# A change to a kernel

A Trainium2 kernel in Tile. Each change is traced through the code before it is run; then its result is given, and at the end why.

## The kernel

This version passes the check below. Parts that the changes do not touch are left out, as marked.

~~~python
from collections import defaultdict
from contextlib import ExitStack
import concourse.bass as bass
import concourse.tile as tile
from concourse import mybir
from concourse._compat import with_exitstack
F32 = mybir.dt.float32
U32 = mybir.dt.uint32
I32 = mybir.dt.int32
AF = mybir.ActivationFunctionType
ALU = mybir.AluOpType
AX = mybir.AxisListType
PSUM = bass.MemoryType.PSUM
DRAM = bass.MemoryType.DRAM
B, T, C = 32, 128, 144
KH = C // 2
CM, CR = 128, 16
NH, HD = 16, 9
FF = 4 * C
NFC = 5
SHARED = 8
NPC = 9
MLP_COLS = NFC * (128 + 128 + C)
PAIR_COLS = NPC * (256 + C)
D = 64
E = 4
G = 4
NG = B // G
EPS = 1e-6
SCALE = HD**-0.5
THETA = 2.0
NSQ = 18
NSQ1 = 4
KP = 80
NB2 = B // 2
SH_A, SH_M, SC_A, SC_M = range(4)
MODC = 4 * (CM + 32)
SLOT = 16
ONE = HD
RSQRT = 0x5F3759DF
TINY = 2.0**-60
MASKED = 2.0**90
ROWS = (0, 2, 1, 3)
K_ID, K_MASK, K_TRI, K_UNIT, K_SU, K_I2, K_SGN = 0, 128, 130, 194, 258, 402, 546
K_THR = K_SGN + D
K_WTS = K_THR + 2 * NSQ
K_ONES = K_WTS + 2 * NSQ
K_END = K_ONES + D
@with_exitstack
def tile_kernel(ctx: ExitStack, tc: tile.TileContext, a: dict, out: bass.AP):
    nc = tc.nc
    ctx.enter_context(tc.manual_schedule())
    const = ctx.enter_context(tc.tile_pool(name="const", bufs=1))
    small = ctx.enter_context(tc.tile_pool(name="small", bufs=4))
    work = ctx.enter_context(tc.tile_pool(name="work", bufs=2))
    dram = ctx.enter_context(tc.tile_pool(name="dram", bufs=1, space=DRAM))
    ps_o = ctx.enter_context(tc.tile_pool(name="ps_o", bufs=1, space=PSUM))
    ps_m = ctx.enter_context(tc.tile_pool(name="ps_m", bufs=7, space=PSUM))
    def bank(shape, name):
        n = 1
        for s in shape[1:]:
            n *= s
        t = ps_m.tile([128, 512], F32, tag="m", name=name)
        v = t[: shape[0], :n]
        if len(shape) == 3:
            v = v.rearrange("p (a b) -> p a b", b=shape[2])
        elif len(shape) == 4:
            v = v.rearrange("p (a b c) -> p a b c", b=shape[2], c=shape[3])
        return v
    cst = const.tile([128, K_END], F32, name="cst")
    ident = cst[:, K_ID : K_ID + 128]
    rmask = cst[:, K_MASK : K_MASK + 2]
    x_sb = const.tile([128, B, C], F32, name="x_sb")
    def load_x(g):
        nc.sync.dma_start(
            x_sb[:, g * G : (g + 1) * G, :],
            a["x"][g * G : (g + 1) * G].rearrange("b t c -> t b c"),
        )
    def load(pool, name, q=None):
        t = pool.tile(list(a[name].shape), F32, name=name)
        (q or nc.sync).dma_start(t, a[name])
        return t
    mlps = const.tile([128, MLP_COLS + 2048], F32, name="mlps")
    hid = const.tile([128, NPC, G, T], F32, name="hid")
    prep = ExitStack()
    pp = prep.enter_context(tc.tile_pool(name="prep", bufs=1))
    pq = prep.enter_context(tc.tile_pool(name="prep_qr", bufs=1))
    pe = prep.enter_context(tc.tile_pool(name="prep_expm", bufs=1))
    pw34 = pe.tile([128, 2, NB2, D], F32, name="pow34")
    def mat(name, tag=None):
        tag = tag or name
        if tag in ("pow1", "pow2"):
            at0 = MLP_COLS + 1024 * (tag == "pow2")
            return mlps[:, at0 : at0 + 1024].rearrange("p (b d) -> p b d", d=D)
        if tag in ("pow3", "pow4"):
            return pw34[:, int(tag == "pow4")]
        if tag in ("hi", "even_lo"):
            at0 = 4 + 2 * (tag == "hi")
            t = hid[:, at0 : at0 + 2].rearrange("p a i t -> p (a i t)")
            return t.rearrange("p (b d) -> p b d", d=D)
        return pe.tile([128, NB2, D], F32, tag=tag, name=name)
    def load_wmod(l, tags):
        w = []
        for k, tag in enumerate(tags):
            t = mat(f"{l}_wmod{k}", tag).rearrange("p b d -> p (b d)")[:KP, : MODC + 2 * C]
            nc.sync.dma_start(t, a[f"{l}_wmod"][:, k, :])
            w.append(t)
        return w
    cond = pp.tile([B, C], F32, name="cond")
    at = pp.tile([128, C + D], F32, name="at")
# ... lines 111 to 116 left out
    gqk = const.tile([128, 2], F32, name="gqk")
# ... lines 118 to 122 left out
    def load_attn(pool, l, q=None):
        p = Block()
        for k in ("wqk", "wqkR", "wv", "wvR", "wproj"):
            setattr(p, k, load(pool, f"{l}_{k}", q))
        return p
    def views(t, n1, n2):
        p = Block()
        p.w1, p.w1R = t[:, : n1 * 128], t[:, n1 * 128 : n1 * 256]
        p.w2 = t[:, n1 * 256 : n1 * 256 + n2 * C].rearrange("p (m c) -> p m c", c=C)
        return p
    def load_mlp(l, at0):
        t = mlps[:, at0 : at0 + MLP_COLS]
        nc.sync.dma_start(t, a[f"{l}_mlp"])
        MLPS.append(views(t, NFC, NFC))
    MLPS = []
# ... lines 138 to 142 left out
    NI = 8
    w4s = []
    def load_W4(c):
        wt = mat(f"wt{c}", ("pow3", "pow4", "even_lo", "odd_lo")[c % 4])[:KP]
        wt = wt.rearrange("p (k i) d -> p k i d", k=2)
        nc.sync.dma_start(wt, a["W4"][:, :, c * NI : (c + 1) * NI, :])
        w4s.append(wt)
# ... lines 150 to 153 left out
    neghalf = const.tile([128, 8], F32, name="neghalf")
    nc.vector.memset(neghalf, -0.5)
    half = const.tile([128, 1], F32, name="half")
    nc.vector.memset(half, 0.5)
    before = const.tile([128, E, E], F32, name="before")
# ... lines 159 to 163 left out
    def ring(shape, name, n, fill):
        bufs = []
        for i in range(n):
            t = const.tile(shape, F32, name=f"{name}{i}")
            fill(t)
            bufs.append(t)
        state = {"i": 0}
        def take():
            state["i"] += 1
            return bufs[(state["i"] - 1) % n]
        return take
    def zeros(t):
        nc.gpsimd.memset(t, 0.0)
    def fill_v(t):
        nc.gpsimd.memset(t, 0.0)
        tv = t.rearrange("p (q r) s -> p q r s", r=2)
        for r in range(2):
            nc.gpsimd.memset(tv[:, :, r, r * SLOT + ONE : r * SLOT + ONE + 1], 1.0)
    def fill_qk(t):
        nc.gpsimd.memset(t, 0.0)
        for i in range(2):
            nc.gpsimd.memset(t[:, 16 + 8 * i : 24 + 8 * i, ONE + i : ONE + i + 1], 1.0)
    nc.gpsimd.memset(hid[:, SHARED], 0.0)
    nc.gpsimd.memset(hid[64:65, SHARED], 1.0)
    take_xr = ring([128, 128], "xr", 7, zeros)
    take_nm = ring([128, 128], "nm", 2, zeros)
    take_qk = ring([128, 32, SLOT], "qkn", 2, fill_qk)
    take_v = ring([128, 2 * NH, 32], "vaug", 2, fill_v)
    cs = pp.tile([B, 2, KH + 1], F32, name="cs")
    nc.vector.memset(cs[:, :, KH : KH + 1], 1.0)
    nc.scalar.activation(cs[:, :, :KH], cond.rearrange("b (k p) -> b k p", p=KH), AF.Silu)
    csT = pp.tile([KH + 1, 2, B], F32, name="csT")
    pst = bank([KH + 1, 2, B], "ps_cs")
    for k in range(2):
        nc.tensor.transpose(pst[:, k, :], cs[:, k, :], ident[:B, :B])
    nc.vector.tensor_copy(csT, pst)
    def rows4(i):
        return slice(32 * i, 32 * i + 32)
    gates = dram.tile([3, 2, B * C], F32, name="gates")
    modM, modR = [], []
    def modulations(n):
        w = w_mods[n]
        mm = const.tile([128, 4, B], F32, name=f"modM{n}")
        mr = const.tile([128, 4, B], F32, name=f"modR{n}")
        ps = bank([128, 8, B], f"ps_mod{n}")
        for c in range(8):
            at0 = (c % 4) * (CM + 32)
            for r in range(1 if c < 4 else 4):
                m, at1 = (CM, at0) if c < 4 else (32, at0 + CM)
                for k in range(2):
                    rows = slice(0, KH + k)
                    nc.tensor.matmul(
                        ps[32 * r : 32 * r + m, c, :], w[k][rows, at1 : at1 + m], csT[rows, k, :],
                        start=k == 0, stop=k == 1,
                    )
        nc.vector.tensor_copy(mm[:, :2, :], ps[:, :2, :])
        nc.vector.tensor_scalar_add(mm[:, 2:, :], ps[:, 2:4, :], 1.0)
        nc.vector.tensor_copy(mr[:, :2, :], ps[:, 4:6, :])
        nc.vector.tensor_scalar_add(mr[:, 2:, :], ps[:, 6:8, :], 1.0)
        modM.append(mm)
        modR.append(mr)
    def layer_gates(n):
        w = w_mods[n]
        psg = bank([B, 2, C], f"ps_gate{n}")
        for c in range(2):
            for k in range(2):
                rows = slice(0, KH + k)
                nc.tensor.matmul(
                    psg[:, c, :], csT[rows, k, :], w[k][rows, MODC + c * C : MODC + (c + 1) * C],
                    start=k == 0, stop=k == 1,
                )
        gsb = pp.tile([B, 2 * C], F32, tag="gsb", name=f"gsb{n}")
        nc.scalar.copy(gsb, psg.rearrange("b n c -> b (n c)"))
        for c in range(2):
            nc.sync.dma_start(
                gates[n, c].rearrange("(b c) -> b c", c=C), gsb[:, c * C : (c + 1) * C]
            )
    def load_gates(layer, g, n):
        t = work.tile([128, G, C], F32, tag=f"gates{n}", name=f"gates_{layer}_{g}_{n}")
        nc.sync.dma_start(
            t.rearrange("p b c -> p (b c)"),
            gates[layer, n, g * G * C : (g + 1) * G * C].partition_broadcast(128),
        )
        return t
    uT = const.tile([128, C], F32, name="uT")
    uM = const.tile([128, D], F32, name="uM")
    uR = const.tile([128, D], F32, name="uR")
    rotU = const.tile([128, NB2, C], F32, name="rotU")
    qr_rest = 3 * D
    def prep_qr():
        ala = pq.tile([128, D], F32, name="ala")
        tri = cst[:, K_TRI : K_TRI + D]
        for j in range(D):
            n = C - j
            cols = slice(j, C + j + 1)
            ps = bank([128, C + 1], f"ps_qr{j}")
            nc.tensor.matmul(
                ps, ident[:, j : j + 1].to_broadcast([128, 128]), at[:, cols], start=True, stop=True
            )
            row = small.tile([128, C + 1], F32, tag="qrr", name=f"qrr{j}", bufs=2)
            s = small.tile([128, 8], F32, tag="qr", name=f"qr{j}")
# ... lines 265 to 267 left out
            junk = small.tile([128, C + 1], F32, tag="qrj", name=f"qrj{j}", bufs=2)
            junk2 = small.tile([128, C + 1], F32, tag="qrk", name=f"qrk{j}", bufs=1)
# ... lines 270 to 289 left out
        v = pq.tile([D, C], F32, name="v")
        nc.vector.tensor_tensor(v, at[:D, :C], cst[:D, K_SU : K_SU + C], ALU.mult)
        dg = pq.tile([D, D], F32, name="dg")
        nc.vector.scalar_tensor_tensor(dg, at[:D, :D], TINY, ala[:D], ALU.add, ALU.add)
        nc.vector.tensor_tensor(dg, dg, idd, ALU.mult)
        ss = pq.tile([D, 1], F32, name="ss")
        junk = small.tile([128, C + 1], F32, tag="qrj", name="qrj_end", bufs=2)
        nc.vector.scalar_tensor_tensor(junk[:D, :C], v, 1.0, v, ALU.mult, ALU.mult, accum_out=ss)
        sgn = pq.tile([D, 1], F32, name="sgn")
# ... lines 299 to 303 left out
        ps = bank([D, D], "ps_yr")
        nc.tensor.matmul(ps, ident[D:, D:], at[D:, :D], start=True, stop=True)
        y = pq.tile([D, D], F32, name="y")
        nc.scalar.copy(y, ps)
        yield
        ps = bank([128, C + 1], "ps_uT")
        for h in range(2):
            rows = slice(h * D, (h + 1) * D)
            nc.tensor.matmul(ps[rows, :C], y, v, start=True, stop=True)
            nc.tensor.matmul(ps[rows, C:], idd, sgn, start=True, stop=True)
        sgns = pq.tile([128, 1], F32, name="sgns")
        nc.vector.tensor_copy(sgns, ps[:, C:])
        nc.vector.tensor_tensor(uT, cst[:, K_I2 : K_I2 + C], ps[:, :C], ALU.add)
        nc.vector.tensor_scalar(uT, uT, sgns, None, ALU.mult)
        ur = pq.tile([D, 128], F32, name="ur")
        nc.vector.memset(ur, 0.0)
        nc.vector.tensor_copy(ur[:, :CR], uT[:D, CM:])
        yield
        yield
        ps = bank([128, 2, D], "ps_u")
        nc.tensor.transpose(ps[:, 0, :], uT[:D, :CM], idd)
        nc.tensor.transpose(ps[:, 1, :], ur, idd)
        nc.vector.tensor_copy(uM, ps[:, 0, :])
        nc.vector.tensor_copy(uR, ps[:, 1, :])
    def prep_expm():
        for n in (1, 2):
            modulations(n)
            layer_gates(n)
            yield
        sgn = pe.tile([128, D], F32, name="sgn")
        nc.vector.tensor_scalar(sgn, cst[:, K_SGN : K_SGN + D], 2.0, 1.0, ALU.mult, ALU.add)
        am = mat("am")
        i2b = cst[:, K_I2 : K_I2 + D].unsqueeze(1).to_broadcast([128, NB2, D])
        raw = mat("raw", "hi").rearrange("p b d -> p (b d)")
        halves = ident.rearrange("p (c g h i) -> p h c g i", c=4, h=2, i=2)
        for t in range(2):
            ps = bank([128, 512], f"ps_a{t}")
# ... lines 341 to 369 left out
        rs_ = pe.tile([128, NB2], F32, name="rowsum")
        nc.vector.tensor_reduce(rs_, am, AX.X, ALU.add, apply_absolute_value=True)
        yield
        ps = bank([NB2, 2, D], "ps_norm")
        nc.tensor.transpose(ps.rearrange("b h d -> b (h d)"), rs_, ident)
        norm = pe.tile([NB2, 2], F32, name="norm")
# ... lines 376 to 379 left out
        used = pe.tile([NB2, 2, NSQ], F32, name="used")
        vals = pe.tile([NB2, 2, NSQ + 1], F32, name="vals")
# ... lines 382 to 401 left out
        ps = bank([128, NB2, NSQ + 1], "ps_vals")
# ... lines 403 to 407 left out
        more = pe.tile([1, 1], mybir.dt.int32, name="more")
        nc.vector.tensor_reduce(more, psm, AX.X, ALU.max)
        step = pe.tile([128, NB2, NSQ + 1], F32, name="step")
# ... lines 411 to 417 left out
        def product(ps, lhs, rhs, c):
            for b in range(NB4):
                for h in range(2):
                    rows = slice(h * D, (h + 1) * D)
                    nc.tensor.matmul(
                        ps[rows, b * D : (b + 1) * D],
                        lhs[rows, c * NB4 + b, :], rhs[rows, c * NB4 + b, :],
                        start=True, stop=True,
                    )
        def products(lhs, rhs, name, take):
            for c in range(2):
                ps = bank([128, 512], f"{name}_{c}")
                product(ps, lhs, rhs, c)
                take(
                    slice(c * NB4, (c + 1) * NB4), ps.rearrange("p (b d) -> p b d", d=D)
                )
                yield
# ... lines 435 to 458 left out
        def sum_and_difference(bs, ps):
            nc.vector.tensor_tensor(rot[:, bs, :], even[:, bs, :], ps, ALU.add)
            nc.vector.tensor_tensor(rotT[:, bs, :], even[:, bs, :], ps, ALU.subtract)
# ... lines 462 to 479 left out
        def square(t):
            mask = step[:, :, t : t + 1].bitcast(U32).to_broadcast([128, NB2, D])
            for c in range(2):
                bs = slice(c * NB4, (c + 1) * NB4)
                pss = []
                for n, (x, y) in enumerate(((rotT, rot), (rot, rotT))):
                    ps = bank([128, 512], f"ps_sq{t}_{c}_{n}")
                    product(ps, x, y, c)
                    pss.append(ps.rearrange("p (b d) -> p b d", d=D))
                nc.vector.copy_predicated(rot[:, bs, :], mask[:, bs, :], pss[0])
                nc.vector.copy_predicated(rotT[:, bs, :], mask[:, bs, :], pss[1])
                yield
# ... lines 492 to 501 left out
    def prep_rot(rotT):
        for b in range(0, NB2, 2):
            ps = bank([128, 2, C], f"ps_ru{b}")
            for i in range(2):
                for h in range(2):
                    rows = slice(h * D, (h + 1) * D)
                    nc.tensor.matmul(
                        ps[rows, i, :], rotT[rows, b + i, :], uT[rows, :], start=True, stop=True
                    )
            nc.scalar.copy(rotU[:, b : b + 2, :], ps)
            yield
    PARAMS = {0: L0}
    st = defaultdict(dict)
    gr = defaultdict(dict)
    def of(s):
        layer, b = divmod(s, B)
        return layer, b, (layer, b // G), b % G
    def ln_stats(pairs):
        n = len(pairs)
        name = "_".join(f"{kind}{s}" for s, kind in pairs)
        mv = small.tile([128, n, 2], F32, tag="mv", name=f"mv_{name}")
        for k, (s, kind) in reversed(list(enumerate(pairs))):
            bs = small.tile([128, 6], F32, tag="st", name=f"st_{kind}_{s}")
            nc.vector.bn_stats(bs, x_sb[:, of(s)[1], :])
            nc.vector.bn_aggr(mv[:, k, :], bs)
        rs = small.tile([128, 2, n], F32, tag="rs", name=f"rs_{name}")
        nc.gpsimd.tensor_scalar(rs[:, 0, :], mv[:, :, 1], 1.0, EPS, ALU.mult, ALU.add)
        nc.gpsimd.tensor_tensor(rs[:, 0, :], rs[:, 0, :], neghalf[:, :n], ALU.pow)
        nc.gpsimd.tensor_scalar(rs[:, 1, :], mv[:, :, 0], -1.0, 0.0, ALU.mult, ALU.add)
        for k, (s, kind) in enumerate(pairs):
            b = of(s)[1]
            minus, r = rs[:, 1, k : k + 1], rs[:, 0, k : k + 1]
            xh = work.tile([128, CM], F32, tag="xh", name=f"xh_{kind}_{s}", bufs=3)
            nc.gpsimd.tensor_scalar(xh, x_sb[:, b, :CM], minus, r, ALU.add, ALU.mult)
            xr = take_xr()
            nc.gpsimd.tensor_scalar(
                xr.rearrange("p (k c) -> p k c", k=4)[:, :, :CR],
                x_sb[:, b, CM:].unsqueeze(1).to_broadcast([128, 4, CR]),
                minus, r, ALU.add, ALU.mult,
            )
            st[s][f"xh_{kind}"], st[s][f"xr_{kind}"] = xh, xr
    def ln_T(s, kind):
        layer, b, g, i = of(s)
        if i == 0:
            for k in ("hM", "hR"):
                gr[g][f"{k}_{kind}"] = work.tile(
                    [128, G, T], F32, tag=f"{k}_{kind}", name=f"{k}_{kind}_{s}"
                )
        sh, sc = (SH_A, SC_A) if kind == "a" else (SH_M, SC_M)
        ps = bank([128, 2, T], f"ps_hT_{kind}_{s}")
        nc.tensor.transpose(ps[:, 0, :], st[s].pop(f"xh_{kind}"), ident)
        nc.tensor.transpose(ps[:, 1, :], st[s].pop(f"xr_{kind}"), ident)
        for k, m in (("hM", modM[layer]), ("hR", modR[layer])):
            nc.scalar.activation(
                gr[g][f"{k}_{kind}"][:, i, :], ps[:, k == "hR", :], AF.Identity,
                bias=m[:, sh, b : b + 1], scale=m[:, sc, b : b + 1],
            )
    def both(main, rest, rest_first):
        for k, products in enumerate((rest, main) if rest_first else (main, rest)):
            for ps, x, y in products:
                nc.tensor.matmul(ps, x, y, start=k == 0, stop=k == 1)
            if k == 0:
                yield
    def by_token(g, kind, i0, n, w, wR, name, rest_first=False):
        hM, hR = gr[g][f"hM_{kind}"], gr[g][f"hR_{kind}"]
        pss = [bank([128, w.shape[1]], f"{name}_{i0 + i}") for i in range(n)]
        yield from both(
            [(ps, hM[:, i0 + i, :], w) for i, ps in enumerate(pss)],
            [(ps, hR[rows4(i), i0 + i, :], wR[rows4(i)]) for i, ps in enumerate(pss)],
            rest_first,
        )
        return pss
    def by_token0(g, i0, n, w, wR, name):
        hM, hR = gr[g]["hM_a"], gr[g]["hR_a"]
        ps = bank([128, n, w.shape[1]], f"{name}_{i0}")
        for i in range(n):
            nc.tensor.matmul(ps[:, i, :], hM[:, i0 + i, :], w, start=True, stop=False)
            nc.tensor.matmul(ps[:, i, :], hR[:, i0 + i, :], wR, start=False, stop=True)
        return ps
    def qk_tiles(g):
        if "qT" not in gr[g]:
            name = f"{g[0]}_{g[1]}"
            gr[g]["qT"] = work.tile([128, 2, G * T], F32, tag="qT", name=f"qT_{name}")
            gr[g]["kT"] = work.tile([128, 4, G * T], F32, tag="kT", name=f"kT_{name}")
        return gr[g]["qT"], gr[g]["kT"]
    def qk_chunks(g):
        p = PARAMS[g[0]]
        hM, hR = gr[g]["hM_a"], gr[g]["hR_a"]
        qT, kT = qk_tiles(g)
        pss = [bank([128, G * T], f"ps_qk_{g[0]}_{g[1]}_{m}") for m in range(4)]
        cols = [slice(128 * m, 128 * m + 128) for m in range(4)]
        yield from both(
            [(ps, p.wqk[:, c], hM) for ps, c in zip(pss, cols)],
            [(ps, p.wqkR[rows4(m), cols[m]], hR[rows4(m)]) for m, ps in enumerate(pss)],
            False,
        )
        for t in range(2):
            nc.scalar.copy(qT[:, t, :], pss[t])
        if g == (1, 0):
            for t in range(2):
                nc.scalar.mul(kT[:, 2 + t, :], pss[2 + t], rmask[:, 1:2])
            gr[g]["k"] = kT, pss[2:]
        else:
            for t in range(2):
                nc.scalar.copy(kT[:, t, :], pss[2 + t])
    def qk_masked(g):
        kT, ks = gr[g].pop("k")
        for t, k in enumerate(ks):
            nc.vector.tensor_scalar(kT[:, t, :], k, rmask[:, 0:1], None, ALU.mult)
    def qk_mask(g, eng, t, r):
        kT = gr[g]["kT"]
        o, k, m = kT[:, 2 * r + t, :], kT[:, t, :], rmask[:, r : r + 1]
        if eng is nc.scalar:
            eng.mul(o, k, m)
        else:
            eng.tensor_scalar(o, k, m, None, ALU.mult)
    QS = [128, 32, HD]
    def qk0_project(s):
        layer, b, g, i = of(s)
        ps = by_token0(g, i, 1, L0.wqk, L0.wqkR, f"ps_qk_{g[1]}")[:, 0, :]
        raw = work.tile(QS, F32, tag="qkraw", name=f"qkraw_{s}")
        sq = work.tile(QS, F32, tag="qksq", name=f"qksq_{s}", bufs=1)
        nc.scalar.copy(raw.rearrange("p s d -> p (s d)"), ps)
        nc.scalar.activation(sq.rearrange("p s d -> p (s d)"), ps, AF.Square, scale=1.0 / 3.0)
        st[s]["raw"], st[s]["sq"] = raw, sq
    def qk0_variance(s):
        va = small.tile([128, 32], F32, tag="qkv", name=f"qkv_{s}", bufs=2)
        nc.vector.tensor_reduce(va, st[s].pop("sq"), AX.X, ALU.add)
        nc.gpsimd.tensor_scalar(va, va, 1.0, EPS, ALU.mult, ALU.add)
        st[s]["va"] = va
    def qk0_guess(s):
        va = st[s]["va"]
        y = small.tile([128, 32], F32, tag="qky", name=f"qky_{s}", bufs=2)
        nc.vector.tensor_scalar(
            y.bitcast(I32), va.bitcast(I32), 1, None, ALU.logical_shift_right
        )
        nc.vector.tensor_scalar(y.bitcast(I32), y.bitcast(I32), -1, RSQRT, ALU.mult, ALU.add)
        st[s]["y"] = y
    def qk0_newton(s, eng=nc.gpsimd):
        va, y = st[s]["va"], st[s]["y"]
        h = small.tile([128, 32], F32, tag="qkh", name=f"qkh_{s}", bufs=1)
        eng.tensor_tensor(h, va, y, ALU.mult)
        eng.tensor_tensor(h, h, y, ALU.mult)
        eng.tensor_scalar(h, h, -0.5, 1.5, ALU.mult, ALU.add)
        eng.tensor_tensor(y, y, h, ALU.mult)
    def qk0_divide(s):
        qk = take_qk()
        nc.vector.tensor_tensor(
            qk[:, :, :HD], st[s].pop("raw"), st[s].pop("y").unsqueeze(2).to_broadcast(QS), ALU.mult
        )
        st[s]["qk"] = qk
    def qk0_T(s):
        layer, b, g, i = of(s)
        qT, kT = qk_tiles(g)
        qk = st[s].pop("qk")
        cols = slice(i * T, (i + 1) * T)
        ps = bank([128, 4, T], f"ps_qkT_{s}")
# ... lines 659 to 664 left out
        nc.scalar.mul(kT[:, 2:, cols], ps[:, 2:, :], rmask[:, 1:2])
    def values(g, i0, n, rest_first=False):
        p = PARAMS[g[0]]
        if g[0] == 0:
# ... lines 669 to 677 left out
        for i, ps in enumerate(pss):
# ... lines 679 to 682 left out
    def largest_T(s, ot):
        st[s]["nmT"] = bank([128, T], f"ps_nm_{s}") if ot is None else ot[:, 3 * T : 4 * T]
        nc.tensor.transpose(st[s]["nmT"], st[s].pop("nm"), ident)
    def largest(s):
        layer, b, g, i = of(s)
        q2 = work.tile([128, 2, T], F32, tag="q2", name=f"q2_{s}")
        nc.vector.tensor_tensor(
            q2, gr[g]["qT"][:, :, i * T : (i + 1) * T],
            st[s].pop("nmT").unsqueeze(1).to_broadcast([128, 2, T]), ALU.add,
        )
        st[s]["q2"] = q2
    def scores(s, w, n):
# ... lines 695 to 729 left out
        if w is not None:
            pr = work.tile([128, 8, T], F32, tag="pr", name=f"pr_{w}_{n}", bufs=4)
# ... lines 732 to 737 left out
    def weigh(s):
        ot = ps_o.tile([128, 512], F32, tag="o", name=f"ps_o_{s}")
# ... lines 740 to 750 left out
        on = work.tile([128, 2, T], F32, tag="on", name=f"on_{s}")
        nc.scalar.copy(on, po)
        st[s]["on"] = on
    def sums(s):
        po = st[s]["ot"][:, : 2 * T].rearrange("p (t q) -> p t q", t=2)
        for t in range(2):
            nc.tensor.transpose(po[:, t, :], st[s]["on"][:, t, :], ident)
        den = po.rearrange("p t (s c) -> p t s c", c=SLOT)[:, :, :, ONE]
        rd = small.tile([128, 2, 8], F32, tag="rd", name=f"rd_{s}")
        nc.vector.reciprocal(rd, den)
        rdx = work.tile([128, 2, 8, SLOT], F32, tag="rdx", name=f"rdx_{s}")
        nc.vector.tensor_copy(rdx, rd.unsqueeze(3).to_broadcast([128, 2, 8, SLOT]))
        st[s]["rdx"] = rdx
    def sums_by_blocks(s):
        on = st[s].pop("on").rearrange("p t q -> p (t q)")
        block = work.tile([128, 2 * T], F32, tag="rdx", name=f"block_{s}")
        nc.vector.transpose(block, on)
        slots = block.rearrange("p (n c) -> p n c", c=SLOT)
        rd = small.tile([128, 2 * 8], F32, tag="rd", name=f"rd_{s}")
        nc.vector.reciprocal(rd, slots[:, :, ONE])
        nc.vector.transpose(slots, rd.unsqueeze(2).to_broadcast([128, 16, SLOT]))
        oT = work.tile([128, 2, T], F32, tag="oT", name=f"oT_{s}")
        nc.vector.tensor_tensor(oT.rearrange("p t q -> p (t q)"), on, block, ALU.mult)
        st[s]["oT"] = oT
    def divide_T(s):
        po = st[s]["ot"][:, : 2 * T].rearrange("p (t q) -> p t q", t=2)
        rdx = st[s].pop("rdx")
        for t in range(2):
            nc.tensor.transpose(po[:, t, :], rdx[:, t, :, :].rearrange("p s c -> p (s c)"), ident)
    def divide(s):
        po = st[s]["ot"][:, : 2 * T].rearrange("p (t q) -> p t q", t=2)
        oT = work.tile([128, 2, T], F32, tag="oT", name=f"oT_{s}")
        nc.vector.tensor_tensor(oT, st[s].pop("on"), po, ALU.mult)
        st[s]["oT"] = oT
    sums_later = []
    def residual(b, ps, gate, name, later=False):
        def add():
            nc.gpsimd.tensor_tensor(x_sb[:, b, :], x_sb[:, b, :], t, ALU.add)
        t = work.tile([128, C], F32, tag="res", name=f"res_{name}", bufs=3)
        nc.vector.tensor_tensor(t, ps, gate, ALU.mult)
        if later:
            sums_later.append(add)
        else:
            add()
    def project_out(s):
        layer, b, g, i = of(s)
        oT, w = st[s].pop("oT"), PARAMS[layer].wproj
        ps = bank([128, C], f"ps_pj_{s}")
        for t in range(2):
            nc.tensor.matmul(ps, oT[:, t, :], w[:, t, :], start=t == 0, stop=t == 1)
        st[s]["pj"] = ps
    def project_sum(s):
        layer, b, g, i = of(s)
        residual(b, st[s].pop("pj"), gr[g]["ga"][:, i, :], f"a_{s}", layer == 0)
    def fc1(g, p, name, m, to, rest_first):
        hM, hR = gr[g]["hM_m"], gr[g]["hR_m"]
        pss = [bank([128, G, T], f"ps_h_{name}_{m + i}") for i in range(len(to))]
        cols = [slice(128 * (m + i), 128 * (m + i) + 128) for i in range(len(to))]
        tiles = [rows4((m + i) % 3) for i in range(len(to))]
        yield from both(
            [(ps, p.w1[:, c], hM) for ps, c in zip(pss, cols)],
            [(ps, p.w1R[r, c], hR[r]) for ps, c, r in zip(pss, cols, tiles)],
            rest_first,
        )
        t = small.tile([128, 1], F32, tag="gelu", name=f"gelu_{name}_{m}", bufs=1)
        nc.scalar.activation(t, half, AF.Gelu_apprx_tanh)
        for ps, i in zip(pss, to):
            n = 64 if g[0] < 2 and i == SHARED else 128
            nc.scalar.activation(hid[:n, i], ps[:n], AF.Gelu_apprx_tanh)
    def fc2(g, w2, i, first, name):
        ps = bank([128, C], f"ps_f_{name}")
        for m in range(NFC):
            at0 = first + m if m < NFC - 1 else SHARED
            nc.tensor.matmul(ps, hid[:, at0, i, :], w2[:, m, :], start=m == 0, stop=m == NFC - 1)
        return ps
    def mlp1(g, m, to, rest_first):
        return fc1(g, MLPS[g[0]], f"{g[0]}_{g[1]}", m, to, rest_first)
    def mlp2(g, i):
        b = g[1] * G + i
        ps = fc2(g, MLPS[g[0]].w2, i, 0, f"{g[0]}_{b}")
        residual(b, ps, gr[g]["gm"][:, i, :], f"m_{g[0]}_{b}")
    def rotate_T(n):
        xM = work.tile([128, G, T], F32, tag="xM", name=f"xM_{n}", bufs=1)
        xR = work.tile([128, G, T], F32, tag="xR", name=f"xR_{n}", bufs=1)
        ps = bank([128, G, T], f"ps_xT_{n}")
        for i in range(G):
            nc.tensor.transpose(ps[:, i, :], x_sb[:, n * G + i, :CM], ident)
        nc.scalar.copy(xM, ps)
        ps = bank([128, G, T], f"ps_xR_{n}")
        for i in range(G):
            xr = take_xr()
            nc.gpsimd.tensor_copy(xr[:, :CR], x_sb[:, n * G + i, CM:])
            nc.tensor.transpose(ps[:, i, :], xr, ident)
        nc.scalar.copy(xR, ps)
        gr["rot", n] = xM, xR
    def rotate_in(n):
        xM, xR = gr.pop(("rot", n))
        ps = bank([128, 2, T], f"ps_z_{n}")
        for u, x in ((uM, xM), (uR, xR)):
            for h in range(2):
                nc.tensor.matmul(
                    ps[h * D : (h + 1) * D], u, x[:, 2 * h : 2 * h + 2, :],
                    start=u is uM, stop=u is uR,
                )
        zT = work.tile([128, 8, T], F32, tag="pr", name=f"zT_{n}", bufs=4)[:, :2, :]
        nc.scalar.copy(zT, ps)
        gr["rot", n] = zT
    def rotate(n):
        zT = gr.pop(("rot", n))
        for i in (0, 2, 1, 3):
            b, rows = n * G + i, slice(i // 2 * D, i // 2 * D + D)
            ps = bank([128, C], f"ps_d_{b}")
            nc.tensor.matmul(
                ps, zT[rows, i % 2, :], rotU[rows, 2 * n + i % 2, :], start=True, stop=True
            )
            nc.vector.tensor_tensor(x_sb[:, b, :], x_sb[:, b, :], ps, ALU.add)
    def gate_logits(g):
        gr[g]["lg"] = lg = small.tile([128, G, E], F32, tag="lg", name=f"lg_{g[1]}", bufs=2)
        hM, hR = gr[g]["hM_m"], gr[g]["hR_m"]
        ps = bank([128, T], f"ps_g_{g[1]}")
        for w, h in ((L3.wgate, hM), (L3.wgateR, hR)):
            for i in range(G):
                nc.tensor.matmul(ps[rows4(i)], w, h[:, i, :], start=h is hM, stop=h is hR)
        lgT = late.tile([128, T], F32, tag="lgT", name=f"lgT_{g[1]}")
        nc.scalar.copy(lgT, ps)
        yield
        ps = bank([128, 128], f"ps_gT_{g[1]}")
        nc.tensor.transpose(ps, lgT, ident)
        nc.vector.tensor_copy(lg, ps.rearrange("p (i e) -> p i e", i=G)[:, :, :E])
    def expert_ranks(g):
        lg = gr[g]["lg"]
        sh = [128, G, E]
        sh4 = [128, G, E, E]
        cw = small.tile(sh, F32, tag="cw", name=f"cw_{g[1]}", bufs=2)
        rank = small.tile(sh, F32, tag="rank", name=f"rank_{g[1]}", bufs=2)
        one = small.tile([128, G, 1], F32, tag="one", name=f"one_{g[1]}", bufs=2)
        gt = small.tile(sh4, F32, tag="gt", name=f"gt_{g[1]}", bufs=2)
        eq = small.tile(sh4, F32, tag="eq", name=f"eq_{g[1]}", bufs=2)
# ... lines 889 to 899 left out
    def expert_weights(g):
        lg, (cw, rank, one) = gr[g].pop("lg"), gr[g]["cw"]
        nc.scalar.activation(lg, lg, AF.Exp)
        nc.vector.tensor_tensor(cw, lg, rank, ALU.mult)
        nc.vector.tensor_reduce(one, cw, AX.X, ALU.add)
        nc.vector.reciprocal(one, one)
        nc.vector.tensor_tensor(cw, cw, one.to_broadcast([128, G, E]), ALU.mult)
        gr[g]["cw"] = cw
    def moe_bias(g, i, by_vector=False):
        if i == 0:
            gr[g]["acc"] = late.tile([128, G, C], F32, tag="acc", name=f"acc_{g[1]}", bufs=2)
        acc = gr[g]["acc"][:, i, :]
        for e in range(E):
# ... lines 913 to 920 left out
            if e:
                t = late.tile([128, C], F32, tag="bias", name=f"bias_{g[1]}_{i}_{e}", bufs=2)
# ... lines 923 to 925 left out
    def moe1(g, pair, part, rest_first):
        to = ((0, 1, 2), (SHARED, 3, 4), (5, 6, 7))[part]
        return fc1(g, PAIRS[pair], f"3_{g[1]}_{pair}", 3 * part, to, rest_first)
    def shared_by_gate(g, pair):
        cwx = late.tile([128, G, 2, 64], F32, tag="cwx", name=f"cwx_{g[1]}_{pair}", bufs=1)
        cw = gr[g]["cw"][:, :, 2 * pair : 2 * pair + 2]
        nc.gpsimd.tensor_copy(cwx, cw.unsqueeze(3).to_broadcast([128, G, 2, 64]))
        yield
        ps = bank([128, G, T], f"ps_cw_{g[1]}_{pair}")
        for i in range(G):
            nc.tensor.transpose(ps[:, i, :], cwx[:, i, :, :].rearrange("p e c -> p (e c)"), ident)
        nc.vector.tensor_tensor(hid[:, SHARED], hid[:, SHARED], ps, ALU.mult)
    def moe2(g, e, i):
        for _ in moe2_parts(g, e, i):
            pass
    def moe2_parts(g, e, i):
        acc, w2, at0 = gr[g]["acc"][:, i, :], PAIRS[e // 2].w2, 4 * (e % 2)
        ps = bank([128, 2, C], f"ps_f_3_{g[1]}_{e}_{i}")
# ... lines 944 to 954 left out
        if e % 2 == 0:
            nc.vector.tensor_tensor(acc, acc, ps[:, 1, :], ALU.add)
    def moe_out(g, i=None, eng=nc.gpsimd):
        bs = slice(0, G) if i is None else slice(i, i + 1)
        acc, gm = gr[g]["acc"][:, bs], gr[g]["gm"][:, bs]
        bs = slice(g[1] * G + bs.start, g[1] * G + bs.stop)
        xg = x_sb[:, bs, :]
        eng.tensor_tensor(acc, acc, gm, ALU.mult)
        eng.tensor_tensor(xg, xg, acc, ALU.add)
        nc.sync.dma_start(out[bs].rearrange("b t c -> t b c"), xg)
    late = L3 = None
    PAIRS = []
    def load_pair(n, t):
        nc.sync.dma_start(t, a[f"L3_{n}_mlp"])
        PAIRS.append(views(t, NPC, NPC))
    def load_late():
        nonlocal late, L3
        prep.close()
        late = ctx.enter_context(tc.tile_pool(name="late", bufs=1))
        q = nc.sync
        PARAMS[1] = load_attn(late, "L2", q)
        load_mlp("L2", MLP_COLS)
        PARAMS[2] = L3 = Block()
        for k in ("wgate", "wgateR"):
            setattr(L3, k, load(late, f"L3_{k}", q))
        load_pair(0, late.tile([128, PAIR_COLS], F32, name="pair0"))
# ... lines 981 to 996 left out
    g2 = const.tile([128, 1], F32, name="g2")
    def without_means():
        nc.vector.tensor_scalar(g2, gqk[:, 0:1], gqk[:, 1:2], None, ALU.mult)
        wm = pp.tile([128, 32], F32, name="wm")
        for w in (L0.wqk, L0.wqkR):
            wh = w.rearrange("p (s d) -> p s d", d=HD)
            nc.vector.tensor_reduce(wm, wh, AX.X, ALU.add)
            nc.vector.tensor_scalar(wm, wm, 1.0 / HD, None, ALU.mult)
            nc.vector.tensor_tensor(wh, wh, wm.unsqueeze(2).to_broadcast([128, 32, HD]), ALU.subtract)
    def first_gates():
        layer_gates(0)
        w_mods.append(load_wmod("L3", ("pow1", "pow2")))
# ... lines 1009 to 1029 left out
    def prepare_expm(tick, gap):
        nonlocal prep_expm
        if prep_expm and (tick >= 0 and gap in ("b", "z") or (tick, gap) == (-2, "z")):
            said = next(prep_expm, 0)
            if said == 0:
                prep_expm = None
            elif said is not None:
                rot_T.append(said)
    GAP = 3
# ... lines 1039 to 1042 left out
    def put(tick, gap, f, *args):
        gaps[tick, gap].append((f, args))
    def put2(tick, gap, to, f, *args):
        halves = []
        def first_half():
            halves.append(f(*args))
            next(halves[0])
        def second_half():
            for _ in halves[0]:
                pass
        put(tick, gap, first_half)
        put(tick, to, second_half)
    for layer in range(3):
# ... lines 1056 to 1153 left out
    def fill(tick, gap):
        prepare_qr(tick, gap)
        while (tick, gap) == (last_prep, "b0") and late is None:
            prepare_qr(tick, gap)
            prepare_expm(tick, gap)
        if gap == ("t" if tick < 0 else "e" if tick < first[1] else "stats") and tick in stats:
            ln_stats(stats.pop(tick))
        for f, args in gaps.pop((tick, gap), ()):
            f(*args)
        prepare_expm(tick, gap)
# ... lines 1164 to 1166 left out
        for layer in range(3):
# ... lines 1168 to 1217 left out
_ATTN = {
# ... lines 1219 to 1222 left out
_MOD = {
# ... lines 1224 to 1246 left out
def kernel(**inputs):
# ... lines 1248 to 1251 left out
    arrays = {"x": inputs["x"], "cond": inputs["cond_1152"]}
# ... lines 1253 to 1257 left out
    def halves(w, b):
        out = np.zeros((KP, 2, w.shape[1]), w.dtype)
        out[:KH] = w.reshape(2, KH, -1).transpose(1, 0, 2)
        out[KH, 1] = b
        return out
    def main_and_rest(name, w, b, n):
        arrays[name] = np.ascontiguousarray(w[:CM])
        rest = np.zeros((4, 32, w.shape[1]), w.dtype)
        rest[:n, :CR] = w[CM:]
        rest[:n, CR] = b
        arrays[f"{name}R"] = rest.reshape(128, -1)
    for name, (wqkv, bqkv, wproj, bproj) in _ATTN.items():
# ... lines 1270 to 1284 left out
        main_and_rest(f"{name}_wv", w[:, 2 * C :], b[2 * C :], 1 if name == "L0" else 4)
        wp = np.zeros((128, 2, C), w.dtype)
        wp[((32 * hj + SLOT * hr)[:, None] + d).ravel(), np.repeat(ht, HD)] = inputs[wproj][src]
        wp[ONE, 0] = inputs[bproj]
        arrays[f"{name}_wproj"] = wp
    def mlp(name, w1, b1, w2):
        rest = np.zeros((128, w1.shape[1]), w1.dtype)
        for m in range(w1.shape[1] // 128):
            k, cols = m % 3, slice(128 * m, 128 * m + 128)
            rest[32 * k : 32 * k + CR, cols] = w1[CM:, cols]
            rest[32 * k + CR, cols] = b1[cols]
        w2 = w2.reshape(-1, 128, C).transpose(1, 0, 2).reshape(128, -1)
        arrays[f"{name}_mlp"] = np.hstack([w1[:CM], rest, w2])
    for l, ks in (("L0", ("w1", "b1", "w2", "b2")), ("L2", ("W_fc1", "b_fc1", "W_fc2", "b_fc2"))):
        w1, b1, w2, b2 = (inputs[f"{l}_cond_{k}"] for k in ks)
        pad = np.zeros((C + 1, 64), w1.dtype)
        w2 = np.vstack([w2, b2, pad[:63, :1].repeat(C, 1)])
        mlp(l, np.hstack([w1, pad[:C]]), np.hstack([b1, pad[C]]), w2)
    for n in range(2):
        w1, b1, w2 = ([inputs[f"L3_cond_{k}"][2 * n + i] for i in range(2)] for k in ("w1", "b1", "w2"))
        w1, b1 = (
            np.concatenate([x[0][..., :384], x[0][..., 512:], x[1][..., 512:], x[0][..., 384:512],
                            x[1][..., :512]], axis=-1)
            for x in (w1, b1)
        )
        w2 = np.vstack([w2[0][:512], w2[1][:512], w2[0][512:], w2[1][512:]])
        mlp(f"L3_{n}", w1, b1, w2)
    arrays["L3_b2"] = inputs["L3_cond_b2"].ravel()
    w = inputs["L3_cond_w_gate"]
    w = np.pad(w, ((0, 0), (0, 32 - E)))
    main_and_rest("L3_wgate", w, np.zeros(32, w.dtype), 1)
    for name, (wn, bn) in _MOD.items():
        w, b = inputs[wn], inputs[bn]
        wm, bm = np.zeros((C, MODC + 2 * C), w.dtype), np.zeros(MODC + 2 * C, w.dtype)
        for i, chunk in enumerate((0, 3, 1, 4)):
            to, src = i * (CM + 32), slice(chunk * C, (chunk + 1) * C)
            wm[:, to : to + C], bm[to : to + C] = w[:, src], b[src]
            if i < 2:
                bm[to + C] = 1.0
            else:
                bm[to + C : to + CM + 32] = -1.0
        for i, chunk in enumerate((2, 5)):
            to, src = MODC + i * C, slice(chunk * C, (chunk + 1) * C)
            wm[:, to : to + C], bm[to : to + C] = w[:, src], b[src]
# ... lines 1329 to 1333 left out
    W, bias = inputs["L1_cond_W"], inputs["L1_cond_b"]
    iu, ju = np.triu_indices(D, k=1)
    w4 = np.zeros((KP, 2, D, D), W.dtype)
    cols = W.T.reshape(2, KH, -1).transpose(1, 0, 2)
# ... lines 1338 to 1343 left out
    for k, v in arrays.items():
        v = np.ascontiguousarray(v)
        feeds[f"in_{k}"] = v
        aps[k] = nc.dram_tensor(f"in_{k}", v.shape, mybir.dt.from_np(v.dtype), kind="ExternalInput").ap()
    out = nc.dram_tensor("out_x", (B, T, C), F32, kind="ExternalOutput").ap()
# ... lines 1349 to 1353 left out
~~~

## The check

Each version is built for the chip and then run in the instruction-level simulator with its race detector on. The run must end, and the outputs must be finite and agree with the reference within bounds. A version can fail by a data race, a semaphore race, a deadlock, NaN or inf, wrong values, a read of memory that it has not written, or a refusal by the build. The simulator fills memory that was never written with NaN and refuses most reads of bytes that still belong to an earlier tile. Tile gives a tile its slot at its first write; tiles of one tag take their slots in the order in which the code first writes them, while other ready work may be reordered; a deadlock over slots is found when the kernel is built. The race detector takes semaphore waits and drains, with what follows from them, as order. Queue order serves between TensorE's matmuls and transposes, except in the row-tile case below; on another engine it does not order a compute instruction's write after an earlier compute instruction's read, whatever the distance. It also counts as data races, when nothing orders them, two engines on one PSUM bank and 32-partition quadrant, reads included; two matmuls from different row tiles of one tiling mode into one bank and quadrant; and two Pool instructions in which different Q7 cores both read or both write the same 16 partitions, the cores being counted from each operand's start partition. A wait on an engine's compute instruction covers its earlier compute instructions. Most reads of SBUF or PSUM bytes last written under another tensor's name are refused, padding included.

## Change 1, to the kernel above

~~~diff
--- before.py
+++ after.py
@@ -185,7 +185,8 @@
             nc.gpsimd.memset(t[:, 16 + 8 * i : 24 + 8 * i, ONE + i : ONE + i + 1], 1.0)
     nc.gpsimd.memset(hid[:, SHARED], 0.0)
     nc.gpsimd.memset(hid[64:65, SHARED], 1.0)
-    take_xr = ring([128, 128], "xr", 7, zeros)
+    take_xr = ring([128, 128], "xr", 3, zeros)
+    take_xg = ring([128, 128], "xg", 5, zeros)
     take_nm = ring([128, 128], "nm", 2, zeros)
     take_qk = ring([128, 32, SLOT], "qkn", 2, fill_qk)
     take_v = ring([128, 2 * NH, 32], "vaug", 2, fill_v)
@@ -200,7 +201,7 @@
     def rows4(i):
         return slice(32 * i, 32 * i + 32)
     gates = dram.tile([3, 2, B * C], F32, name="gates")
-    modM, modR = [], []
+    modM, modR, modG = [], [], []
     def modulations(n):
         w = w_mods[n]
         mm = const.tile([128, 4, B], F32, name=f"modM{n}")
@@ -220,8 +221,14 @@
         nc.vector.tensor_scalar_add(mm[:, 2:, :], ps[:, 2:4, :], 1.0)
         nc.vector.tensor_copy(mr[:, :2, :], ps[:, 4:6, :])
         nc.vector.tensor_scalar_add(mr[:, 2:, :], ps[:, 6:8, :], 1.0)
+        mg = const.tile([128, 4, NG], F32, name=f"modG{n}")
+        for i in range(G):
+            nc.gpsimd.tensor_copy(
+                mg[rows4(i)], mr[rows4(i)].rearrange("p k (g i) -> p k g i", i=G)[:, :, :, i]
+            )
         modM.append(mm)
         modR.append(mr)
+        modG.append(mg)
     def layer_gates(n):
         w = w_mods[n]
         psg = bank([B, 2, C], f"ps_gate{n}")
@@ -247,7 +254,8 @@
         return t
     uT = const.tile([128, C], F32, name="uT")
     uM = const.tile([128, D], F32, name="uM")
-    uR = const.tile([128, D], F32, name="uR")
+    uR = const.tile([128, G, D], F32, name="uR")
+    nc.gpsimd.memset(uR, 0.0)
     rotU = const.tile([128, NB2, C], F32, name="rotU")
     qr_rest = 3 * D
     def prep_qr():
@@ -317,14 +325,18 @@
         nc.vector.tensor_scalar(uT, uT, sgns, None, ALU.mult)
         ur = pq.tile([D, 128], F32, name="ur")
         nc.vector.memset(ur, 0.0)
-        nc.vector.tensor_copy(ur[:, :CR], uT[:D, CM:])
+        nc.vector.tensor_copy(
+            ur.rearrange("p (i c) -> p i c", i=G)[:, :, :CR],
+            uT[:D, CM:].unsqueeze(1).to_broadcast([D, G, CR]),
+        )
         yield
         yield
         ps = bank([128, 2, D], "ps_u")
         nc.tensor.transpose(ps[:, 0, :], uT[:D, :CM], idd)
         nc.tensor.transpose(ps[:, 1, :], ur, idd)
         nc.vector.tensor_copy(uM, ps[:, 0, :])
-        nc.vector.tensor_copy(uR, ps[:, 1, :])
+        for i in range(G):
+            nc.vector.tensor_copy(uR[rows4(i), i, :], ps[rows4(i), 1, :])
     def prep_expm():
         for n in (1, 2):
             modulations(n)
@@ -529,32 +541,43 @@
         nc.gpsimd.tensor_tensor(rs[:, 0, :], rs[:, 0, :], neghalf[:, :n], ALU.pow)
         nc.gpsimd.tensor_scalar(rs[:, 1, :], mv[:, :, 0], -1.0, 0.0, ALU.mult, ALU.add)
         for k, (s, kind) in enumerate(pairs):
-            b = of(s)[1]
+            layer, b, g, i = of(s)
             minus, r = rs[:, 1, k : k + 1], rs[:, 0, k : k + 1]
             xh = work.tile([128, CM], F32, tag="xh", name=f"xh_{kind}_{s}", bufs=3)
             nc.gpsimd.tensor_scalar(xh, x_sb[:, b, :CM], minus, r, ALU.add, ALU.mult)
-            xr = take_xr()
-            nc.gpsimd.tensor_scalar(
-                xr.rearrange("p (k c) -> p k c", k=4)[:, :, :CR],
-                x_sb[:, b, CM:].unsqueeze(1).to_broadcast([128, 4, CR]),
-                minus, r, ALU.add, ALU.mult,
-            )
-            st[s][f"xh_{kind}"], st[s][f"xr_{kind}"] = xh, xr
+            if (layer, kind) == (0, "a"):
+                xr = st[s]["xr_a"] = take_xr()
+                to = xr[:, :CR]
+            else:
+                if i == 0:
+                    gr[g][f"xr_{kind}"] = take_xg()
+                to = gr[g][f"xr_{kind}"][:, 32 * i : 32 * i + CR]
+            nc.gpsimd.tensor_scalar(to, x_sb[:, b, CM:], minus, r, ALU.add, ALU.mult)
+            st[s][f"xh_{kind}"] = xh
     def ln_T(s, kind):
         layer, b, g, i = of(s)
+        single = (layer, kind) == (0, "a")
         if i == 0:
-            for k in ("hM", "hR"):
+            for k in ("hM", "hR") if single else ("hM",):
                 gr[g][f"{k}_{kind}"] = work.tile(
                     [128, G, T], F32, tag=f"{k}_{kind}", name=f"{k}_{kind}_{s}"
                 )
         sh, sc = (SH_A, SC_A) if kind == "a" else (SH_M, SC_M)
         ps = bank([128, 2, T], f"ps_hT_{kind}_{s}")
         nc.tensor.transpose(ps[:, 0, :], st[s].pop(f"xh_{kind}"), ident)
-        nc.tensor.transpose(ps[:, 1, :], st[s].pop(f"xr_{kind}"), ident)
-        for k, m in (("hM", modM[layer]), ("hR", modR[layer])):
+        todo = [(gr[g][f"hM_{kind}"][:, i, :], modM[layer], b)]
+        if single:
+            nc.tensor.transpose(ps[:, 1, :], st[s].pop("xr_a"), ident)
+            todo.append((gr[g]["hR_a"][:, i, :], modR[layer], b))
+        elif i == G - 1:
+            nc.tensor.transpose(ps[:, 1, :], gr[g].pop(f"xr_{kind}"), ident)
+            hR = work.tile([128, T], F32, tag=f"hG_{kind}", name=f"hG_{kind}_{s}")
+            gr[g][f"hR_{kind}"] = hR
+            todo.append((hR, modG[layer], g[1]))
+        for k, (to, m, c) in enumerate(todo):
             nc.scalar.activation(
-                gr[g][f"{k}_{kind}"][:, i, :], ps[:, k == "hR", :], AF.Identity,
-                bias=m[:, sh, b : b + 1], scale=m[:, sc, b : b + 1],
+                to, ps[:, k, :], AF.Identity,
+                bias=m[:, sh, c : c + 1], scale=m[:, sc, c : c + 1],
             )
     def both(main, rest, rest_first):
         for k, products in enumerate((rest, main) if rest_first else (main, rest)):
@@ -567,10 +590,17 @@
         pss = [bank([128, w.shape[1]], f"{name}_{i0 + i}") for i in range(n)]
         yield from both(
             [(ps, hM[:, i0 + i, :], w) for i, ps in enumerate(pss)],
-            [(ps, hR[rows4(i), i0 + i, :], wR[rows4(i)]) for i, ps in enumerate(pss)],
+            [(ps, hR[rows4(i0 + i)], wR[rows4(i0 + i)]) for i, ps in enumerate(pss)],
             rest_first,
         )
         return pss
+    def rest_by_batch(pss, wR, cols, hR):
+        return [
+            (pss[m][:, i * T : (i + 1) * T], wR[rows4(i), cols[m]], hR[rows4(i)])
+            for k in range(G)
+            for m in range(len(pss))
+            for i in ((m + k) % G,)
+        ]
     def by_token0(g, i0, n, w, wR, name):
         hM, hR = gr[g]["hM_a"], gr[g]["hR_a"]
         ps = bank([128, n, w.shape[1]], f"{name}_{i0}")
@@ -592,7 +622,7 @@
         cols = [slice(128 * m, 128 * m + 128) for m in range(4)]
         yield from both(
             [(ps, p.wqk[:, c], hM) for ps, c in zip(pss, cols)],
-            [(ps, p.wqkR[rows4(m), cols[m]], hR[rows4(m)]) for m, ps in enumerate(pss)],
+            rest_by_batch(pss, p.wqkR, cols, hR),
             False,
         )
         for t in range(2):
@@ -806,10 +836,9 @@
         hM, hR = gr[g]["hM_m"], gr[g]["hR_m"]
         pss = [bank([128, G, T], f"ps_h_{name}_{m + i}") for i in range(len(to))]
         cols = [slice(128 * (m + i), 128 * (m + i) + 128) for i in range(len(to))]
-        tiles = [rows4((m + i) % 3) for i in range(len(to))]
         yield from both(
             [(ps, p.w1[:, c], hM) for ps, c in zip(pss, cols)],
-            [(ps, p.w1R[r, c], hR[r]) for ps, c, r in zip(pss, cols, tiles)],
+            rest_by_batch([ps.rearrange("p i t -> p (i t)") for ps in pss], p.w1R, cols, hR),
             rest_first,
         )
         t = small.tile([128, 1], F32, tag="gelu", name=f"gelu_{name}_{m}", bufs=1)
@@ -831,27 +860,31 @@
         residual(b, ps, gr[g]["gm"][:, i, :], f"m_{g[0]}_{b}")
     def rotate_T(n):
         xM = work.tile([128, G, T], F32, tag="xM", name=f"xM_{n}", bufs=1)
-        xR = work.tile([128, G, T], F32, tag="xR", name=f"xR_{n}", bufs=1)
+        xR = work.tile([128, T], F32, tag="xR", name=f"xR_{n}", bufs=1)
         ps = bank([128, G, T], f"ps_xT_{n}")
         for i in range(G):
             nc.tensor.transpose(ps[:, i, :], x_sb[:, n * G + i, :CM], ident)
         nc.scalar.copy(xM, ps)
-        ps = bank([128, G, T], f"ps_xR_{n}")
-        for i in range(G):
-            xr = take_xr()
-            nc.gpsimd.tensor_copy(xr[:, :CR], x_sb[:, n * G + i, CM:])
-            nc.tensor.transpose(ps[:, i, :], xr, ident)
+        ps = bank([128, T], f"ps_xR_{n}")
+        xr = take_xg()
+        nc.gpsimd.tensor_copy(
+            xr.rearrange("p (i c) -> p i c", i=G)[:, :, :CR], x_sb[:, n * G : n * G + G, CM:]
+        )
+        nc.tensor.transpose(ps, xr, ident)
         nc.scalar.copy(xR, ps)
         gr["rot", n] = xM, xR
     def rotate_in(n):
         xM, xR = gr.pop(("rot", n))
         ps = bank([128, 2, T], f"ps_z_{n}")
-        for u, x in ((uM, xM), (uR, xR)):
-            for h in range(2):
-                nc.tensor.matmul(
-                    ps[h * D : (h + 1) * D], u, x[:, 2 * h : 2 * h + 2, :],
-                    start=u is uM, stop=u is uR,
-                )
+        for h in range(2):
+            nc.tensor.matmul(
+                ps[h * D : (h + 1) * D], uM, xM[:, 2 * h : 2 * h + 2, :], start=True, stop=False
+            )
+        for i in (0, 2, 1, 3):
+            h = i // 2
+            nc.tensor.matmul(
+                ps[h * D : (h + 1) * D, i % 2, :], uR[:, i, :], xR, start=False, stop=True
+            )
         zT = work.tile([128, 8, T], F32, tag="pr", name=f"zT_{n}", bufs=4)[:, :2, :]
         nc.scalar.copy(zT, ps)
         gr["rot", n] = zT
@@ -868,9 +901,12 @@
         gr[g]["lg"] = lg = small.tile([128, G, E], F32, tag="lg", name=f"lg_{g[1]}", bufs=2)
         hM, hR = gr[g]["hM_m"], gr[g]["hR_m"]
         ps = bank([128, T], f"ps_g_{g[1]}")
-        for w, h in ((L3.wgate, hM), (L3.wgateR, hR)):
-            for i in range(G):
-                nc.tensor.matmul(ps[rows4(i)], w, h[:, i, :], start=h is hM, stop=h is hR)
+        for i in range(G):
+            nc.tensor.matmul(ps[rows4(i)], L3.wgate, hM[:, i, :], start=True, stop=False)
+        for i in range(G):
+            nc.tensor.matmul(
+                ps[rows4(i)], L3.wgateR[:, 32 * i : 32 * i + 32], hR, start=False, stop=True
+            )
         lgT = late.tile([128, T], F32, tag="lgT", name=f"lgT_{g[1]}")
         nc.scalar.copy(lgT, ps)
         yield
@@ -1290,9 +1326,10 @@
     def mlp(name, w1, b1, w2):
         rest = np.zeros((128, w1.shape[1]), w1.dtype)
         for m in range(w1.shape[1] // 128):
-            k, cols = m % 3, slice(128 * m, 128 * m + 128)
-            rest[32 * k : 32 * k + CR, cols] = w1[CM:, cols]
-            rest[32 * k + CR, cols] = b1[cols]
+            cols = slice(128 * m, 128 * m + 128)
+            for k in range(G):
+                rest[32 * k : 32 * k + CR, cols] = w1[CM:, cols]
+                rest[32 * k + CR, cols] = b1[cols]
         w2 = w2.reshape(-1, 128, C).transpose(1, 0, 2).reshape(128, -1)
         arrays[f"{name}_mlp"] = np.hstack([w1[:CM], rest, w2])
     for l, ks in (("L0", ("w1", "b1", "w2", "b2")), ("L2", ("W_fc1", "b_fc1", "W_fc2", "b_fc2"))):
@@ -1313,6 +1350,10 @@
     w = inputs["L3_cond_w_gate"]
     w = np.pad(w, ((0, 0), (0, 32 - E)))
     main_and_rest("L3_wgate", w, np.zeros(32, w.dtype), 1)
+    rest = np.zeros((128, 128), w.dtype)
+    for i in range(G):
+        rest[32 * i : 32 * i + CR, 32 * i : 32 * i + 32] = w[CM:]
+    arrays["L3_wgateR"] = rest
     for name, (wn, bn) in _MOD.items():
         w, b = inputs[wn], inputs[bn]
         wm, bm = np.zeros((C, MODC + 2 * C), w.dtype), np.zeros(MODC + 2 * C, w.dtype)
~~~

### Trace

1. Inventory, in diff order.
 - `take_xr` shrinks from 7 to 3 [128,128] tiles; a new `take_xg` ring has 5.
 - `modG{n}`: a [128,4,8] const tile, filled by four Pool copies from `mr`.
 - `uR` becomes [128,4,64], memset by Pool; `ur` holds the 16 rest columns four times; four Vector copies fill `uR`.
 - `ln_stats`: only layer 0 kind "a" keeps one `xr` per batch; other kinds share one `xg` per group, 32 columns per batch.
 - `ln_T`: one rest transpose at `i == G - 1`, into `hG_{kind}` [128,128].
 - `by_token`: row tile `i0 + i`. `rest_by_batch` is new, used by `qk_chunks` and `fc1`.
 - `rotate_T`/`rotate_in`: one packed `xR`, with four `uR[:, i, :]` matmuls.
 - `gate_logits`: `wgateR` is [128,128]. `mlp` replicates the rest rows four times.

2. Rings. Does any reader see unwritten bytes? Every `xg` tile is zeroed by `zeros`, and `ln_stats` and `rotate_T` only ever write columns 32i..32i+15, so columns 16..31 of each block stay 0. For layer 0 only `xr[:, :CR]` is written and the rest stays 0. There `by_token0` contracts all 128 rows; `main_and_rest` with n=1 leaves zero weight rows beyond 16 for `L0_wv`. The host lines for `wqkR` are left out. No unwritten read arises from these tiles.

3. `modG`. `mr` is written on four 32-row blocks by `for r in range(1 if c < 4 else 4)`. View "p k (g i) -> p k g i" with i=4 gives g=8; `[:, :, :, i]` is [32,4,8], matching `mg[rows4(i)]`. Block i, column g holds batch 4g+i, which is the batch whose features land in rows 32i of the transposed tile. Pool copies SBUF to SBUF, which is legal. Each copy touches different partitions, so the core numbering from the start partition brings no shared 16-partition block within `mg` or `mr`. Shapes and values agree.

4. `ln_T` for a group: at i=3 the transpose of `xg` gives rows 32i..32i+15 = batch i; the activation uses `modG[layer]` column g[1]. Row 32i+16 gets bias 1.0 from `bm[to + C] = 1.0` for the bias weight. The two `todo` entries use `ps[:, 0]` and `ps[:, 1]`, both written. For i=0..2 only `ps[:, 0]` is read. Fine.

5. `rotate_in`. `uM` for h=0 starts partitions 0-63, columns 0..255; `uR` with `start=False` follows, i=0 to `ps[0:64,0]`, i=2 to `ps[64:128,0]`, and so on. `uR[:, i]` is zero outside rows 32i, as memset; K is 128, so no row tiles arise. The written bits were set by `uM` over both column blocks, so by the bits all four accumulate. `ur` transposed has rows 32i..32i+15 equal to the rest and others 0. The rows agree.

6. `gate_logits`: `wgateR[:, 32i:32i+32]` is nonzero only in rows 32i..32i+15, with K=128. Each quadrant is started by its own main matmul and then added to. `load` takes the shape from the array, 128 columns. It closes.

7. `by_token`: `rows4(i0 + i)` with i0+i in 0..3, one bank per i. Each bank gets one K=128 matmul and one K=32 matmul, so no two row tiles of one mode share a bank. It closes.

8. `rest_by_batch` in `qk_chunks`, four banks, `both(..., False)`. The main products fill banks 0..3 with `start=True`, N=512. Then the rest list by hand:
 - k=0: (bank 0, i=0), (bank 1, i=1), (bank 2, i=2), (bank 3, i=3).
 - k=1: (bank 0, i=1), (bank 1, i=2), (bank 2, i=3), (bank 3, i=0).
 - k=3: (bank 0, i=3), and last (bank 3, i=2).
 Operands are `wR[rows4(i), cols[m]]` and `hR[rows4(i)]`: K=32, row tile 32i. M=128, so every output covers all four quadrants of bank m, columns 128i..128i+127.

9. Question: what orders (bank 0, row tile 0) before (bank 0, row tile 1)? The columns are disjoint, but the Trainium skill's PSUM page says different row tiles cannot access the same bank at the same time and that software must synchronise them; disjoint columns collide all the same. Between the two lie three matmuls and no wait on the first: `for ps, x, y in products: nc.tensor.matmul(...)` issues them back to back. The one `yield` in `both` comes between main and rest, not among the rest. The rotation only spaces a bank's visits by four issues (three in `fc1` with three chunks).

10. Can an intermediate instruction supply the order? Row tile 1's matmul into bank 1 precedes row tile 1's into bank 0, within one row tile; but nothing ties bank 0's row tile 0 matmul to it. The TensorE page has matmuls of different row groups running concurrently, starting about 4 ns apart, so four issues of N=128 overlap. The check takes queue order between TensorE instructions except between different row tiles of one tiling mode in one bank and quadrant. Tile leaves two TensorE instructions with queue order only, so it adds no wait. The pair is unordered.

11. The replaced code gave chunk m the row tile `rows4(m)`, one row tile per bank, which avoided the pair. In `fc1` the old `tiles` list had the same property. Now each `fc1` bank receives row tiles 0..3, with K=32 and M=128. The fault thus meets every `fc1` call, from layer 0's MLP on, and `qk_chunks` afterwards.

12. Further place: `fc1` with `rest_first` true. Then the four rest slices all carry `start=True` into one bank. Each start clears the bits of the whole 2 KiB bank, so after the fourth only its 128 columns are marked; the main matmul over 512 columns, `start=False`, overwrites the other 384 and drops their rest and bias. By the PSUM page that would be wrong values. Which calls pass true is in left-out lines, so this is conditional.

13. Space: `hR_m` at 2 KiB per buffer gives way to `hG_a` and `hG_m` at 512 B each; `xR` loses 1.5 KiB; `uR`, the rings, `modG` and `wgateR` add a little. No space refusal is indicated.

14. Weighing. The cross-row-tile writes into one bank and quadrant in `rest_by_batch` occur on every schedule, with no wait to order them. The possible loss from `rest_first` hangs on left-out lines. The forecast is a data race, first met in the layer 0 `fc1`.

Verdict before the run: it fails with a data race (chance of passing: 7 in 100).

### Result

The version failed with a data race.

~~~text
PsumBankConflict: PSUM bank conflict (core 0): PE WRITE(ps_h_0_0_0_2589) and the earlier PE WRITE(ps_h_0_0_0_2589) both use PSUM bank 6, partitions 0-31, and nothing orders them: the earlier instruction is PE instruction #894 and engine PE is only synchronized with PE instructions through #881. PSUM collision: two Tensor Engine matmuls from different row tiles (stationary operands at SBUF partitions 0 and 32, tiling mode 32x128) write the same PSUM bank quadrant (partitions 0-127 and 0-127) without ordering. The PE array runs different row tiles of one tiling mode concurrently; on trn2 this is NRT error 1004 (PSUM_COLLISION) at 4 or more fp32 columns per matmul and silently wrong sums at 1-2 columns.
Prior Instruction I-2592 :  PE Matmult wait:S[Activation_49]>=218 out=[dt.float32@ps_h_0_0_0_2589_set:[[512, 128], [1, 128]]] in=[dt.float32@hG_m_3_1940_set:[[128, 32], [1, 128]], dt.float32@mlps_76_set+640:[[4048, 32], [1, 128]]] start_tensor_calc=True stop_tensor_calc=False tile_size=(32, 128) tile_position=(0, 0) 
Current Instruction I-2595 :  PE Matmult out=[dt.float32@ps_h_0_0_0_2589_set+128:[[512, 128], [1, 128]]] in=[dt.float32@hG_m_3_1940_set+4096:[[128, 32], [1, 128]], dt.float32@mlps_76_set+130176:[[4048, 32], [1, 128]]] start_tensor_calc=True stop_tensor_calc=False tile_size=(32, 128) tile_position=(32, 0) 
~~~

## Why change 1 failed

Another version passed the same check. Against the failing version (the hunks that bear on the fault; 5 others are left out):

~~~diff
--- before.py
+++ after.py
@@ -571,14 +571,20 @@
             todo.append((gr[g]["hR_a"][:, i, :], modR[layer], b))
         elif i == G - 1:
             nc.tensor.transpose(ps[:, 1, :], gr[g].pop(f"xr_{kind}"), ident)
-            hR = work.tile([128, T], F32, tag=f"hG_{kind}", name=f"hG_{kind}_{s}")
-            gr[g][f"hR_{kind}"] = hR
-            todo.append((hR, modG[layer], g[1]))
+            hG = work.tile([128, T], F32, tag=f"hG_{kind}", name=f"hG_{kind}_{s}", bufs=1)
+            gr[g][f"hG_{kind}"] = hG
+            todo.append((hG, modG[layer], g[1]))
         for k, (to, m, c) in enumerate(todo):
             nc.scalar.activation(
                 to, ps[:, k, :], AF.Identity,
                 bias=m[:, sh, c : c + 1], scale=m[:, sc, c : c + 1],
             )
+        if not single and i == G - 1:
+            hR = work.tile([128, G, T], F32, tag=f"hR_{kind}", name=f"hR_{kind}_{s}")
+            gr[g][f"hR_{kind}"] = hR
+            for m in range(4 if kind == "a" else 3):
+                for j in range(G):
+                    nc.sync.dma_start(hR[rows4(m), j, :], hG[rows4(j)])
     def both(main, rest, rest_first):
         for k, products in enumerate((rest, main) if rest_first else (main, rest)):
             for ps, x, y in products:
@@ -586,21 +592,14 @@
             if k == 0:
                 yield
     def by_token(g, kind, i0, n, w, wR, name, rest_first=False):
-        hM, hR = gr[g][f"hM_{kind}"], gr[g][f"hR_{kind}"]
+        hM, hG = gr[g][f"hM_{kind}"], gr[g][f"hG_{kind}"]
         pss = [bank([128, w.shape[1]], f"{name}_{i0 + i}") for i in range(n)]
         yield from both(
             [(ps, hM[:, i0 + i, :], w) for i, ps in enumerate(pss)],
-            [(ps, hR[rows4(i0 + i)], wR[rows4(i0 + i)]) for i, ps in enumerate(pss)],
+            [(ps, hG[rows4(i0 + i)], wR[rows4(i0 + i)]) for i, ps in enumerate(pss)],
             rest_first,
         )
         return pss
-    def rest_by_batch(pss, wR, cols, hR):
-        return [
-            (pss[m][:, i * T : (i + 1) * T], wR[rows4(i), cols[m]], hR[rows4(i)])
-            for k in range(G)
-            for m in range(len(pss))
-            for i in ((m + k) % G,)
-        ]
     def by_token0(g, i0, n, w, wR, name):
         hM, hR = gr[g]["hM_a"], gr[g]["hR_a"]
         ps = bank([128, n, w.shape[1]], f"{name}_{i0}")
@@ -622,7 +621,7 @@
         cols = [slice(128 * m, 128 * m + 128) for m in range(4)]
         yield from both(
             [(ps, p.wqk[:, c], hM) for ps, c in zip(pss, cols)],
-            rest_by_batch(pss, p.wqkR, cols, hR),
+            [(ps, p.wqkR[rows4(m), cols[m]], hR[rows4(m)]) for m, ps in enumerate(pss)],
             False,
         )
         for t in range(2):
@@ -836,9 +835,10 @@
         hM, hR = gr[g]["hM_m"], gr[g]["hR_m"]
         pss = [bank([128, G, T], f"ps_h_{name}_{m + i}") for i in range(len(to))]
         cols = [slice(128 * (m + i), 128 * (m + i) + 128) for i in range(len(to))]
+        tiles = [rows4((m + i) % 3) for i in range(len(to))]
         yield from both(
             [(ps, p.w1[:, c], hM) for ps, c in zip(pss, cols)],
-            rest_by_batch([ps.rearrange("p i t -> p (i t)") for ps in pss], p.w1R, cols, hR),
+            [(ps, p.w1R[r, c], hR[r]) for ps, c, r in zip(pss, cols, tiles)],
             rest_first,
         )
         t = small.tile([128, 1], F32, tag="gelu", name=f"gelu_{name}_{m}", bufs=1)
~~~

`rest_by_batch` causes it: for each bank `m` it lists four K=32 products, `for i in ((m + k) % G,)`, each from `wR[rows4(i), cols[m]]` and `hR[rows4(i)]`, so row tiles 0, 32, 64 and 96 all write bank `m`.

This `fc1` call has three chunks. The issue order is (bank 0, i=0), (bank 1, i=1), (bank 2, i=2), then (bank 0, i=1): I-2592 and I-2595, three issues apart. The offsets agree: 4096 = 32·128 in `hG_m_3`, and 130176 = 32·4048 + 640 in `mlps`. Columns 0..127 and 128..255 are disjoint, but bank and quadrants are shared, and PE is synchronized only through #881, while the earlier write is #894.

The deciding rule is in the check, the message and the Trainium skill's PSUM page: queue order does not serve between two matmuls from different row tiles of one tiling mode into one bank and quadrant, and such row tiles may not access the bank together.

The repair cures it. `rest_by_batch` goes; DMAs copy each batch's rows of `hG` into `hR[rows4(m), j, :]`, and `qk_chunks` and `fc1` again issue one 512-column rest product per bank from one row tile.

A chip would be harmed: at 4 or more fp32 columns the page reports error 1004, and each product here writes 128.

The trace in hindsight. The forecast was right, by the right cause. Step 9 decided it, with step 11 naming the `fc1` of layer 0. Step 12 rested on left-out lines for `rest_first`; the message settles it, since I-2592 and I-2595 are rest products with `start_tensor_calc=True`. So the second fault was present too: by the PSUM page each start clears the bank's bits, leaving 128 of 512 columns marked, and the main product would overwrite the other 384 (not run, as the race stops it first). The passing version lacks it: one rest product covers all 512 columns. That `qk_chunks` would fail the same way is not run.

To carry over. When a K=128 or single-row-tile product is split into K=32 products, list for each PSUM bank which row tiles write it; disjoint columns or a few issues between do not order them, and a start on each slice clears the whole bank's bits on the quadrants it writes.
